# A change to a kernel

A Trainium2 kernel in raw Bass. Each change is traced through the code before it is run; then its result is given, and at the end why.

## The inputs

The reference program's inputs, by name, type and shape:

~~~text
r_dense_features: float32 [512, 128]
ids: int32 [512, 26]
tbl_0: float32 [125000, 128]
tbl_1: float32 [1000, 128]
tbl_2: float32 [1000, 128]
tbl_3: float32 [1250, 128]
tbl_4: float32 [1000, 128]
tbl_5: float32 [12500, 128]
tbl_6: float32 [12500, 128]
tbl_7: float32 [1250, 128]
tbl_8: float32 [12500, 128]
tbl_9: float32 [1000, 128]
tbl_10: float32 [1000, 128]
tbl_11: float32 [12500, 128]
tbl_12: float32 [12500, 128]
tbl_13: float32 [1000, 128]
tbl_14: float32 [1000, 128]
tbl_15: float32 [12500, 128]
tbl_16: float32 [1000, 128]
tbl_17: float32 [1000, 128]
tbl_18: float32 [12500, 128]
tbl_19: float32 [1250, 128]
tbl_20: float32 [12500, 128]
tbl_21: float32 [1250, 128]
tbl_22: float32 [12500, 128]
tbl_23: float32 [1000, 128]
tbl_24: float32 [1000, 128]
tbl_25: float32 [1000, 128]
W_top1: float32 [607, 512]
b_top1: float32 [512]
W_top2: float32 [512, 256]
b_top2: float32 [256]
W_top3: float32 [256, 1]
~~~

## The kernel

This version passes the check below.

~~~python
from contextlib import ExitStack
import concourse.bass as bass
from concourse import mybir
F32 = mybir.dt.float32
F16 = mybir.dt.float16
BF16 = mybir.dt.bfloat16
I32 = mybir.dt.int32
ALU = mybir.AluOpType
ACT = mybir.ActivationFunctionType
P = 128
Q = 32
PACK = 4
TABBUF = 3
ROWBUF = 3
WARM = 9
LOOKED_UP = (2, 3, 5, 10, 11)
GROUPS = ((0, 4, 4), (1, 6, 3), (6, 3, 2), (14, 1, 3), (17, 1, 4), (21, 1, 4), (25, 1, 2))
ORDER = (("gram", 0), ("gram", 1), ("group", 0), ("gram", 2), ("group", 1), ("gram", 3), ("group", 2),
         ("dense", 0), ("pairs", 0), ("pairs", 1), ("group", 3), ("pairs", 2), ("pairs", 3), ("pairs", 4),
         ("group", 4), ("pairs", 5), ("pairs", 6), ("group", 5), ("layer", 2), ("group", 6), ("layer", 3))
def dlrm_tower(nc, dense, ids, ids_T, tables, w1, b1, w2, b2, w3, out):
    B, D = dense.shape
    NT = len(tables)
    F = NT + 1
    T = B // P
    N1, N2 = w2.shape
    M1, M2 = N1 // P, N2 // P
    PAIRS = F * (F - 1) // 2
    NG = len(GROUPS)
    ZC = -(-(F - 1) // 4)
    U = len(LOOKED_UP)
    V = tables[LOOKED_UP[0] - 1].shape[0]
    VC = 8
    VP = V // VC
    VBITS = 11
    features = [[a + s * i for i in range(n)] for a, s, n in GROUPS]
    fetched = [f for group in features for f in group if f >= 1]
    assert M1 == 4 and M2 == 2 and D == P and B == T * P and F <= Q and w1.shape[0] == 2 * D + PAIRS
    assert sorted(fetched + list(LOOKED_UP)) == list(range(1, F))
    assert V == VC * VP and VP <= P and V <= 2 ** VBITS
    assert all(tables[f - 1].shape[0] == V for f in LOOKED_UP)
    assert [k for what, k in ORDER if what == "pairs"] == list(range(ZC))
    assert [k for what, k in ORDER if what == "group"] == list(range(NG))
    STEPS = 4
    NQ = P // (PACK * STEPS)
    def quads(c):
        return min(4, F - 1 - 4 * c)
    ctx = ExitStack()
    with ctx:
        def sb(name, shape, dt=F32):
            return ctx.enter_context(nc.sbuf_tensor(name, shape, dt))
        def ps(name, shape):
            return ctx.enter_context(nc.psum_tensor(name, shape, F32))
        def sem(name):
            return ctx.enter_context(nc.semaphore(name))
        ids_sb = sb("ids_sb", [P, T, NT], I32)
        dense_rows = sb("dense_rows", [P, T, D])
        rows = sb("rows", [P, ROWBUF, len(fetched), D])
        ident = sb("ident", [P, P])
        xT = sb("xT", [P, T, P, Q])
        z = sb("z", [P, ZC, B])
        w_pair = sb("w_pair", [P, ZC, N1])
        w_dense = sb("w_dense", [P, N1])
        w_dense2 = sb("w_dense2", [P, N1])
        w2_sb = sb("w2_sb", [P, M1, N2])
        w3_sb = sb("w3_sb", [P, M2])
        b1_sb = sb("b1_sb", [P, M1])
        b2_sb = sb("b2_sb", [P, M2])
        h1 = sb("h1", [P, M1, P])
        h2 = sb("h2", [P, M2, P])
        y = sb("y", [1, P, T])
        warm = sb("warm", [P, 2])
        warm_pe = sb("warm_pe", [P, 4 * P], BF16)
        row_id = sb("row_id", [VP, VC])
        ids_all = [sb(f"ids_all{i}", [VP, B], I32) for i in range(2)]
        ids_16 = [sb(f"ids_16{i}", [VP, B], F16) for i in range(2)]
        onehot = [sb(f"onehot{i}", [VP, VC, B], BF16) for i in range(2)]
        table = [sb(f"table{i}", [VP, VC, D]) for i in range(TABBUF)]
        rest = [sb(f"rest{i}", [VP, VC, D]) for i in range(2)]
        low = [sb(f"low{i}", [VP, VC, D], BF16) for i in range(2)]
        turned = [ps(f"turned{i}", [P, 4, P]) for i in range(2)]
        gram = [ps(f"gram{i}", [P, NQ, P]) for i in range(2)]
        mlp = [ps(f"mlp{e}", [P, 2, 2 * P]) for e in range(2)]
        H1 = M1 // 2
        ids_in = sem("ids_in")
        dense_in = sem("dense_in")
        small_in = sem("small_in")
        wd_in = sem("wd_in")
        pair_in = sem("pair_in")
        ids_all_in = [sem(f"ids_all_in{u}") for u in range(U)]
        table_in = [sem(f"table_in{u}") for u in range(U)]
        gathered = [[sem(f"gathered{t}_{k}") for k in range(NG)] for t in range(T)]
        warm_in = sem("warm_in")
        warm_pe_in = sem("warm_pe_in")
        ident_zero = sem("ident_zero")
        ident_ready = sem("ident_ready")
        row_id_ready = sem("row_id_ready")
        pair_zero = sem("pair_zero")
        pads_zero = sem("pads_zero")
        wd_ready = sem("wd_ready")
        ids_16_ready = sem("ids_16_ready")
        onehot_ready = sem("onehot_ready")
        rest_ready = sem("rest_ready")
        low_ready = sem("low_ready")
        lookup_ready = sem("lookup_ready")
        lookup_out = sem("lookup_out")
        turned_ready = sem("turned_ready")
        xt_act = sem("xt_act")
        xt_dve = sem("xt_dve")
        gram_ready = sem("gram_ready")
        z_act = sem("z_act")
        z_dve = sem("z_dve")
        p1_ready = [sem(f"p1_ready{e}") for e in range(2)]
        h1_act = sem("h1_act")
        h1_dve = sem("h1_dve")
        p2_ready = [sem(f"p2_ready{e}") for e in range(2)]
        h2_act = sem("h2_act")
        h2_dve = sem("h2_dve")
        p3_ready = sem("p3_ready")
        y_ready = sem("y_ready")
        out_done = sem("out_done")
        block = ctx.enter_context(nc.Block())
        @block.sync
        def _(sp):
            sp.dma_start(ids_sb[:, :, :], ids.rearrange("(p t) f -> p t f", t=T)).then_inc(ids_in, 16)
            sp.dma_start(dense_rows[:, :, :], dense.rearrange("(p t) d -> p t d", t=T)).then_inc(dense_in, 16)
            sp.dma_start(w_dense[:, :], w1[0:D, :]).then_inc(wd_in, 16)
            sp.dma_start(w_dense2[:, :], w1[D + PAIRS:2 * D + PAIRS, :]).then_inc(wd_in, 16)
            sp.wait_ge(pair_zero, 1)
            for g in range(F - 1):
                c, j = divmod(g, 4)
                first = D + g * (F - 1) - g * (g - 1) // 2
                sp.dma_start(w_pair[Q * j + g + 1:Q * j + F, c, :], w1[first:first + F - 1 - g, :]).then_inc(pair_in, 16)
            sp.dma_start(b1_sb[:, :], b1.rearrange("(p m) -> p m", m=M1)).then_inc(small_in, 16)
            sp.dma_start(b2_sb[:, :], b2.rearrange("(p m) -> p m", m=M2)).then_inc(small_in, 16)
            sp.dma_start(w3_sb[:, :], w3.rearrange("(p m) o -> p (m o)", m=M2)).then_inc(small_in, 16)
            sp.dma_start(w2_sb[:, :, :], w2.rearrange("(p m) n -> p m n", m=M1)).then_inc(small_in, 16)
            sp.wait_ge(y_ready, T)
            sp.dma_start(out.rearrange("b o -> o b"), y[:, :, :].rearrange("o p t -> o (p t)")).then_inc(out_done, 16)
            sp.wait_ge(out_done, 16)
        @block.gpsimd
        def _(pool):
            pool.memset(warm[:, 0:1], 0.0).then_inc(warm_in, 1)
            pool.iota(row_id[:, :], [[1, VC]], base=0, channel_multiplier=VC,
                      allow_small_or_imprecise_dtypes=True).then_inc(row_id_ready, 1)
            pool.memset(ident[:, :], 0.0).then_inc(ident_zero, 1)
            pool.wait_ge(ident_zero, 1)
            pool.affine_select(out=ident[:, :], in_=ident[:, :], compare_op=ALU.not_equal, fill=1.0,
                               base=0, pattern=[[-1, P]], channel_multiplier=1).then_inc(ident_ready, 1)
            pool.wait_ge(ids_in, 16)
            for t in range(T):
                if t >= ROWBUF:
                    pool.wait_ge(turned_ready, NG * (t - ROWBUF + 1))
                for i, f in enumerate(fetched):
                    k = next(k for k in range(NG) if f in features[k])
                    pool.indirect_dma_start(
                        rows[:, t % ROWBUF, i, :], None, tables[f - 1],
                        bass.IndirectOffsetOnAxis(ap=ids_sb[:, t, f - 1:f], axis=0),
                    ).then_inc(gathered[t][k], 16)
        def groups_after_part(u, n):
            first = 3 * U - (NG - 1)
            k = 3 * u + n - first
            return [k] * (k >= 0) + [NG - 1] * (k == NG - 2)
        def collect(eng, copy, t, k, done):
            i = t * NG + k
            a, s, n = GROUPS[k]
            eng.wait_ge(turned_ready, i + 1)
            copy(xT[:, t, :, a:a + s * (n - 1) + 1:s],
                 turned[i % 2][:, 0:n, :].rearrange("p f b -> p b f")).then_inc(done, 1)
        def regroup(eng, copy, t, m, samples, done):
            n = t * STEPS + m
            eng.wait_ge(gram_ready, n + 1)
            for s in samples:
                for j in range(4):
                    cs = sum(1 for c in range(ZC) if quads(c) > j)
                    at = (F - 1) * s + j
                    src = gram[n % 2][Q * s:Q * (s + 1), :, at:at + 4 * (cs - 1) + 1:4]
                    at = t * P + PACK * NQ * m + s
                    dst = z[Q * j:Q * (j + 1), 0:cs, at:at + PACK * (NQ - 1) + 1:PACK]
                    last = copy(dst, src.rearrange("p q c -> p c q"))
            last.then_inc(done, 1)
        @block.scalar
        def _(act):
            def copy(dst, src):
                return nc.scalar.activation(dst, src, ACT.Copy)
            def load_ids(u):
                f = LOOKED_UP[u]
                src = ids_T[f - 1:f, :]
                src = bass.AP(src.tensor, src.offset, [[0, VP], [1, B]])
                act.dma_start(ids_all[u % 2][:, :], src).then_inc(ids_all_in[u], 16)
            def load_table(u):
                src = tables[LOOKED_UP[u] - 1].rearrange("(p c) d -> p c d", c=VC)
                act.dma_start(table[u % TABBUF][:, :, :], src).then_inc(table_in[u], 16)
            def narrow_ids(u):
                act.wait_ge(ids_all_in[u], 16)
                if u >= 2:
                    act.wait_ge(onehot_ready, VC * (u - 1))
                copy(ids_16[u % 2][:, :], ids_all[u % 2][:, :]).then_inc(ids_16_ready, 1)
            load_ids(0)
            load_table(0)
            act.wait_ge(warm_in, 1)
            copy(warm[:, 1:2], warm[:, 0:1])
            load_ids(1)
            for u in range(1, TABBUF):
                load_table(u)
            for u in range(2):
                narrow_ids(u)
                if u + 2 < U:
                    act.wait_ge(ids_16_ready, u + 1)
                    load_ids(u + 2)
            for u in range(U):
                if u + 2 < U:
                    narrow_ids(u + 2)
                    if u + 4 < U:
                        act.wait_ge(ids_16_ready, u + 3)
                        load_ids(u + 4)
                for n in range(3):
                    if n == 2:
                        act.wait_ge(lookup_ready, u + 1)
                        if u + TABBUF < U:
                            load_table(u + TABBUF)
                        copy(xT[:, :, :, LOOKED_UP[u]].rearrange("d t p -> d p t"),
                             mlp[u % 2][:, :, :].rearrange("d a (p t) -> d (a p) t", t=T)).then_inc(lookup_out, 1)
                    for k in groups_after_part(u, n):
                        if k % 2 == 0:
                            collect(act, copy, 0, k, xt_act)
            for t in range(T):
                for what, k in ORDER:
                    if what == "gram":
                        regroup(act, copy, t, k, (2, 3), z_act)
                    elif what == "group" and t + 1 < T and ((t + 1) * NG + k) % 2 == 0:
                        collect(act, copy, t + 1, k, xt_act)
                    elif what == "pairs" and k == ZC - 1:
                        if t == 0:
                            act.wait_ge(small_in, 64)
                        act.wait_ge(p1_ready[1], t + 1)
                        for m in range(H1, M1):
                            last = nc.scalar.activation(h1[:, m, :], mlp[1][:, m - H1, 0:P], ACT.Relu,
                                                        bias=b1_sb[:, m:m + 1])
                        last.then_inc(h1_act, 1)
                    elif what == "layer" and k == 2:
                        act.wait_ge(p2_ready[1], t + 1)
                        nc.scalar.activation(h2[:, 1, :], mlp[1][:, 0, 0:P], ACT.Relu,
                                             bias=b2_sb[:, 1:2]).then_inc(h2_act, 1)
        @block.vector
        def _(dve):
            def copy(dst, src):
                return nc.vector.tensor_copy(dst, src)
            def make_onehot(u):
                dve.wait_ge(ids_16_ready, u + 1)
                if u >= 2:
                    dve.wait_ge(lookup_ready, u - 1)
                for c in range(VC):
                    nc.vector.tensor_scalar(onehot[u % 2][:, c, :], ids_16[u % 2][:, :], row_id[:, c:c + 1],
                                            None, ALU.is_equal).then_inc(onehot_ready, 1)
            def split_table(u):
                dve.wait_ge(table_in[u], 16)
                if u >= 2:
                    dve.wait_ge(lookup_ready, u - 1)
                a, r = table[u % TABBUF], rest[u % 2]
                nc.vector.tensor_tensor(r[:, :, :], a[:, :, :], upper(a), ALU.subtract).then_inc(rest_ready, 1)
                dve.wait_ge(rest_ready, u + 1)
                nc.vector.tensor_tensor(low[u % 2][:, :, :], r[:, :, :], upper(r), ALU.subtract).then_inc(low_ready, 1)
            nc.vector.memset(warm_pe[:, :], 0.0).then_inc(warm_pe_in, 1)
            nc.vector.memset(w_pair[:, :, :], 0.0).then_inc(pair_zero, 1)
            dve.wait_ge(row_id_ready, 1)
            for u in range(U):
                make_onehot(u)
                split_table(u)
            dve.wait_ge(wd_in, 32)
            nc.vector.tensor_tensor(w_dense[:, :], w_dense[:, :], w_dense2[:, :], ALU.add).then_inc(wd_ready, 1)
            for k in range(1, NG, 2):
                if k == NG - 2:
                    nc.vector.memset(xT[:, :, :, F:Q], 0.0).then_inc(pads_zero, 1)
                collect(dve, copy, 0, k, xt_dve)
            for t in range(T):
                for what, k in ORDER:
                    if what == "gram":
                        regroup(dve, copy, t, k, (0, 1), z_dve)
                    elif what == "group" and t + 1 < T and ((t + 1) * NG + k) % 2 == 1:
                        collect(dve, copy, t + 1, k, xt_dve)
                    elif what == "pairs" and k == ZC - 1:
                        if t == 0:
                            dve.wait_ge(small_in, 64)
                        dve.wait_ge(p1_ready[0], t + 1)
                        for m in range(H1):
                            last = nc.vector.tensor_scalar(h1[:, m, :], mlp[0][:, m, 0:P], b1_sb[:, m:m + 1], 0.0,
                                                           ALU.add, ALU.max)
                        last.then_inc(h1_dve, 1)
                    elif what == "layer" and k == 2:
                        dve.wait_ge(p2_ready[0], t + 1)
                        nc.vector.tensor_scalar(h2[:, 0, :], mlp[0][:, 0, 0:P], b2_sb[:, 0:1], 0.0,
                                                ALU.add, ALU.max).then_inc(h2_dve, 1)
                    elif what == "layer" and k == 3:
                        dve.wait_ge(p3_ready, t + 1)
                        nc.vector.tensor_copy(y[:, :, t], mlp[0][0:1, 1, 0:P]).then_inc(y_ready, 1)
        @block.tensor
        def _(pe):
            def lookup(u):
                pe.wait_ge(table_in[u], 16)
                if u >= 2:
                    pe.wait_ge(lookup_out, u - 1)
                parts = (upper(table[u % TABBUF]), upper(rest[u % 2]), low[u % 2][:, :, :])
                for n, part in enumerate(parts):
                    if n == 1:
                        pe.wait_ge(low_ready, u + 1)
                    for c in range(VC):
                        if n == 0:
                            pe.wait_ge(onehot_ready, VC * u + c + 1)
                        last = nc.tensor.matmul(mlp[u % 2][:, :, :].rearrange("p a b -> p (a b)"), part[:, c, :],
                                                onehot[u % 2][:, c, :], start=(n == 0 and c == 0),
                                                stop=(n == 2 and c == VC - 1))
                    if n == 2:
                        last.then_inc(lookup_ready, 1)
                    for k in groups_after_part(u, n):
                        transposes(0, k)
            def transposes(t, k):
                i = t * NG + k
                if i == 0:
                    pe.wait_ge(ident_ready, 1)
                    pe.wait_ge(dense_in, 16)
                pe.wait_ge(gathered[t][k], 16 * sum(1 for f in features[k] if f >= 1))
                if i >= 2:
                    pe.wait_ge(xt_dve if i % 2 else xt_act, i // 2)
                for n, f in enumerate(features[k]):
                    src = rows[:, t % ROWBUF, fetched.index(f), :] if f else dense_rows[:, t, :]
                    last = nc.tensor.transpose(turned[i % 2][:, n, :], src, ident[:, :])
                last.then_inc(turned_ready, 1)
            def grams(t, m):
                n = t * STEPS + m
                if n == 0:
                    pe.wait_ge(lookup_out, U)
                    pe.wait_ge(pads_zero, 1)
                if m == 0:
                    pe.wait_ge(xt_act, (NG * (t + 1) + 1) // 2)
                    pe.wait_ge(xt_dve, NG * (t + 1) // 2)
                if n >= 2:
                    pe.wait_ge(z_act, n - 1)
                    pe.wait_ge(z_dve, n - 1)
                for i in range(NQ):
                    at = PACK * (NQ * m + i)
                    four = xT[:, t, at:at + PACK, :]
                    last = nc.tensor.matmul(gram[n % 2][:, i, 0:PACK * (F - 1)].rearrange("p (s g) -> p s g", s=PACK),
                                            four.rearrange("p s f -> p (s f)"), four[:, :, 0:F - 1],
                                            start=True, stop=True)
                last.then_inc(gram_ready, 1)
            def layer1_dense(t):
                if t == 0:
                    pe.wait_ge(wd_ready, 1)
                else:
                    pe.wait_ge(y_ready, t)
                    pe.wait_ge(h2_act, t)
                for m in range(M1):
                    nc.tensor.matmul(mlp[m // H1][:, m % H1, 0:P], w_dense[:, m:N1:M1], xT[:, t, :, 0],
                                     start=(m % H1 == 0), stop=False, skip_group_check=True)
            def layer1_pairs(t, c):
                if c == 0:
                    if t == 0:
                        pe.wait_ge(pair_in, 16 * (F - 1))
                    pe.wait_ge(z_act, STEPS * (t + 1))
                    pe.wait_ge(z_dve, STEPS * (t + 1))
                rows_c = Q * quads(c)
                for m in range(M1):
                    last = nc.tensor.matmul(mlp[m // H1][:, m % H1, 0:P], w_pair[0:rows_c, c, m:N1:M1],
                                            z[0:rows_c, c, t * P:(t + 1) * P],
                                            start=False, stop=(c == ZC - 1), skip_group_check=True)
                    if c == ZC - 1 and m % H1 == H1 - 1:
                        last.then_inc(p1_ready[m // H1], 1)
            def layer2(t):
                if t == 0:
                    pe.wait_ge(small_in, 64)
                pe.wait_ge(h1_dve, t + 1)
                for m in range(M2):
                    for k in range(M1):
                        if m == 0 and k == H1:
                            pe.wait_ge(h1_act, t + 1)
                        last = nc.tensor.matmul(mlp[m][:, 0, 0:P], w2_sb[:, k, m:N2:M2], h1[:, k, :],
                                                start=(k == 0), stop=(k == M1 - 1))
                    last.then_inc(p2_ready[m], 1)
            def layer3(t):
                for k in range(M2):
                    pe.wait_ge(h2_act if k else h2_dve, t + 1)
                    last = nc.tensor.matmul(mlp[0][0:1, 1, 0:P], w3_sb[:, k:k + 1], h2[:, k, :],
                                            start=(k == 0), stop=(k == M2 - 1))
                last.then_inc(p3_ready, 1)
            pe.wait_ge(warm_pe_in, 1)
            for _ in range(WARM):
                nc.tensor.matmul(mlp[1][:, :, :].rearrange("p a b -> p (a b)"), warm_pe[:, 0:P], warm_pe[:, :],
                                 start=True, stop=True)
            for u in range(U):
                lookup(u)
            for t in range(T):
                for what, k in ORDER:
                    if what == "gram":
                        grams(t, k)
                    elif what == "dense":
                        layer1_dense(t)
                    elif what == "pairs":
                        layer1_pairs(t, k)
                    elif what == "layer":
                        (layer2 if k == 2 else layer3)(t)
                    elif t + 1 < T:
                        transposes(t + 1, k)
def upper(a):
    return a[:, :, :].bitcast(BF16).rearrange("p c (d h) -> p c d h", h=2)[:, :, :, 1]
_TABLES = [f"tbl_{i}" for i in range(26)]
_INS = ["r_dense_features", "ids", *_TABLES, "W_top1", "b_top1", "W_top2", "b_top2", "W_top3"]
def kernel(**inputs):
    import numpy as _np
    import concourse.bacc as _bacc
    from concourse import mybir as _mybir
    from concourse.bass_utils import run_bass_kernel_spmd as _run
    nc = _bacc.Bacc("TRN2", target_bir_lowering=False, num_devices=1)
    arrays, ap = {}, {}
    for name in _INS:
        a = _np.ascontiguousarray(inputs[name])
        arrays[f"in_{name}"] = a
        ap[name] = nc.dram_tensor(f"in_{name}", a.shape, _mybir.dt.from_np(a.dtype), kind="ExternalInput").ap()
    ids_T = _np.ascontiguousarray(_np.asarray(inputs["ids"]).T)
    arrays["in_ids_T"] = ids_T
    ap["ids_T"] = nc.dram_tensor("in_ids_T", ids_T.shape, _mybir.dt.from_np(ids_T.dtype), kind="ExternalInput").ap()
    batch = inputs["ids"].shape[0]
    out = nc.dram_tensor("out_y", (batch, 1), _mybir.dt.float32, kind="ExternalOutput").ap()
    dlrm_tower(nc, ap["r_dense_features"], ap["ids"], ap["ids_T"], [ap[n] for n in _TABLES], ap["W_top1"], ap["b_top1"],
               ap["W_top2"], ap["b_top2"], ap["W_top3"], out)
    r = _run(nc, [arrays], core_ids=[0])
    return r.results[0]["out_y"]
~~~

## The check

Each version is built for the chip and then run in the instruction-level simulator with its race detector on. The run must end, and the outputs must be finite and agree with the reference within bounds. A version can fail by a data race, a semaphore race, a deadlock, NaN or inf, wrong values, a read of memory that it has not written, or a refusal by the build. The simulator fills memory that was never written with NaN and refuses most reads of bytes that still belong to an earlier tile.

## Change 1, to the kernel above

~~~diff
--- before.py
+++ after.py
@@ -2,6 +2,7 @@
 import concourse.bass as bass
 from concourse import mybir
 F32 = mybir.dt.float32
+F32R = mybir.dt.float32r
 F16 = mybir.dt.float16
 BF16 = mybir.dt.bfloat16
 I32 = mybir.dt.int32
@@ -12,12 +13,12 @@
 PACK = 4
 TABBUF = 3
 ROWBUF = 3
-WARM = 9
-LOOKED_UP = (2, 3, 5, 10, 11)
-GROUPS = ((0, 4, 4), (1, 6, 3), (6, 3, 2), (14, 1, 3), (17, 1, 4), (21, 1, 4), (25, 1, 2))
+WARM = 12
+LOOKED_UP = (2, 3, 5, 10, 11, 14, 15)
+GROUPS = ((0, 4, 4), (1, 6, 3), (6, 3, 2), (16, 1, 4), (20, 1, 4), (24, 1, 3))
 ORDER = (("gram", 0), ("gram", 1), ("group", 0), ("gram", 2), ("group", 1), ("gram", 3), ("group", 2),
-         ("dense", 0), ("pairs", 0), ("pairs", 1), ("group", 3), ("pairs", 2), ("pairs", 3), ("pairs", 4),
-         ("group", 4), ("pairs", 5), ("pairs", 6), ("group", 5), ("layer", 2), ("group", 6), ("layer", 3))
+         ("dense", 0), ("pairs", 0), ("pairs", 1), ("group", 3), ("pairs", 2), ("pairs", 3),
+         ("group", 4), ("layer", 2), ("group", 5), ("layer", 3))
 def dlrm_tower(nc, dense, ids, ids_T, tables, w1, b1, w2, b2, w3, out):
     B, D = dense.shape
     NT = len(tables)
@@ -27,7 +28,9 @@
     M1, M2 = N1 // P, N2 // P
     PAIRS = F * (F - 1) // 2
     NG = len(GROUPS)
-    ZC = -(-(F - 1) // 4)
+    BLOCKS = -(-F // 4)
+    ZC = (BLOCKS + 1) // 2
+    MOVED = BLOCKS - ZC
     U = len(LOOKED_UP)
     V = tables[LOOKED_UP[0] - 1].shape[0]
     VC = 8
@@ -39,12 +42,13 @@
     assert sorted(fetched + list(LOOKED_UP)) == list(range(1, F))
     assert V == VC * VP and VP <= P and V <= 2 ** VBITS
     assert all(tables[f - 1].shape[0] == V for f in LOOKED_UP)
+    assert BLOCKS == 7 and ZC == 4
     assert [k for what, k in ORDER if what == "pairs"] == list(range(ZC))
     assert [k for what, k in ORDER if what == "group"] == list(range(NG))
     STEPS = 4
     NQ = P // (PACK * STEPS)
-    def quads(c):
-        return min(4, F - 1 - 4 * c)
+    def slot(b, c):
+        return c if c < ZC else c - MOVED if b < MOVED else c - ZC
     ctx = ExitStack()
     with ctx:
         def sb(name, shape, dt=F32):
@@ -58,7 +62,10 @@
         rows = sb("rows", [P, ROWBUF, len(fetched), D])
         ident = sb("ident", [P, P])
         xT = sb("xT", [P, T, P, Q])
-        z = sb("z", [P, ZC, B])
+        z = sb("z", [P, 2, BLOCKS, P])
+        low_rows = sb("low_rows", [P, MOVED])
+        high_rows = sb("high_rows", [P, MOVED])
+        ones = sb("ones", [P, MOVED])
         w_pair = sb("w_pair", [P, ZC, N1])
         w_dense = sb("w_dense", [P, N1])
         w_dense2 = sb("w_dense2", [P, N1])
@@ -74,10 +81,10 @@
         row_id = sb("row_id", [VP, VC])
         ids_all = [sb(f"ids_all{i}", [VP, B], I32) for i in range(2)]
         ids_16 = [sb(f"ids_16{i}", [VP, B], F16) for i in range(2)]
-        onehot = [sb(f"onehot{i}", [VP, VC, B], BF16) for i in range(2)]
+        onehot = [sb(f"onehot{i}", [VP, VC, B], F32R) for i in range(2)]
         table = [sb(f"table{i}", [VP, VC, D]) for i in range(TABBUF)]
-        rest = [sb(f"rest{i}", [VP, VC, D]) for i in range(2)]
-        low = [sb(f"low{i}", [VP, VC, D], BF16) for i in range(2)]
+        high = [sb(f"high{i}", [VP, VC, D], F32R) for i in range(2)]
+        low = [sb(f"low{i}", [VP, VC, D], F32R) for i in range(2)]
         turned = [ps(f"turned{i}", [P, 4, P]) for i in range(2)]
         gram = [ps(f"gram{i}", [P, NQ, P]) for i in range(2)]
         mlp = [ps(f"mlp{e}", [P, 2, 2 * P]) for e in range(2)]
@@ -100,7 +107,7 @@
         wd_ready = sem("wd_ready")
         ids_16_ready = sem("ids_16_ready")
         onehot_ready = sem("onehot_ready")
-        rest_ready = sem("rest_ready")
+        high_ready = sem("high_ready")
         low_ready = sem("low_ready")
         lookup_ready = sem("lookup_ready")
         lookup_out = sem("lookup_out")
@@ -110,6 +117,10 @@
         gram_ready = sem("gram_ready")
         z_act = sem("z_act")
         z_dve = sem("z_dve")
+        z_low_rows = sem("z_low_rows")
+        z_ready = sem("z_ready")
+        ones_ready = sem("ones_ready")
+        masks_ready = sem("masks_ready")
         p1_ready = [sem(f"p1_ready{e}") for e in range(2)]
         h1_act = sem("h1_act")
         h1_dve = sem("h1_dve")
@@ -120,6 +131,9 @@
         y_ready = sem("y_ready")
         out_done = sem("out_done")
         block = ctx.enter_context(nc.Block())
+        def pair_row(a, b):
+            return D + a * (F - 1) - a * (a - 1) // 2 + b - a - 1
+        pair_loads = F - 1 + sum(BLOCKS - ZC - b for b in range(MOVED)) * 4
         @block.sync
         def _(sp):
             sp.dma_start(ids_sb[:, :, :], ids.rearrange("(p t) f -> p t f", t=T)).then_inc(ids_in, 16)
@@ -129,8 +143,16 @@
             sp.wait_ge(pair_zero, 1)
             for g in range(F - 1):
                 c, j = divmod(g, 4)
-                first = D + g * (F - 1) - g * (g - 1) // 2
-                sp.dma_start(w_pair[Q * j + g + 1:Q * j + F, c, :], w1[first:first + F - 1 - g, :]).then_inc(pair_in, 16)
+                n = min(4 * (c + ZC), F) - g - 1
+                first = pair_row(g, g + 1)
+                sp.dma_start(w_pair[Q * j + g + 1:Q * j + g + 1 + n, slot(c, c), :], w1[first:first + n, :])\
+                    .then_inc(pair_in, 16)
+            for f in range(4 * MOVED):
+                b = f // 4
+                for c, n in [(c, min(4, F - 4 * c)) for c in range(b + ZC, BLOCKS)]:
+                    first = pair_row(f, 4 * c)
+                    sp.dma_start(w_pair[f:f + Q * (n - 1) + 1:Q, slot(b, c), :], w1[first:first + n, :])\
+                        .then_inc(pair_in, 16)
             sp.dma_start(b1_sb[:, :], b1.rearrange("(p m) -> p m", m=M1)).then_inc(small_in, 16)
             sp.dma_start(b2_sb[:, :], b2.rearrange("(p m) -> p m", m=M2)).then_inc(small_in, 16)
             sp.dma_start(w3_sb[:, :], w3.rearrange("(p m) o -> p (m o)", m=M2)).then_inc(small_in, 16)
@@ -147,6 +169,14 @@
             pool.wait_ge(ident_zero, 1)
             pool.affine_select(out=ident[:, :], in_=ident[:, :], compare_op=ALU.not_equal, fill=1.0,
                                base=0, pattern=[[-1, P]], channel_multiplier=1).then_inc(ident_ready, 1)
+            pool.memset(ones[:, :], 1.0).then_inc(ones_ready, 1)
+            pool.wait_ge(ones_ready, 1)
+            for j in range(4):
+                rows_j = slice(Q * j, Q * (j + 1))
+                pool.affine_select(out=low_rows[rows_j, :], in_=ones[rows_j, :], compare_op=ALU.is_gt, fill=0.0,
+                                   base=4, pattern=[[4, MOVED]], channel_multiplier=-1).then_inc(masks_ready, 1)
+                pool.affine_select(out=high_rows[rows_j, :], in_=ones[rows_j, :], compare_op=ALU.is_ge, fill=0.0,
+                                   base=-4 * ZC, pattern=[[-4, MOVED]], channel_multiplier=1).then_inc(masks_ready, 1)
             pool.wait_ge(ids_in, 16)
             for t in range(T):
                 if t >= ROWBUF:
@@ -158,8 +188,8 @@
                         bass.IndirectOffsetOnAxis(ap=ids_sb[:, t, f - 1:f], axis=0),
                     ).then_inc(gathered[t][k], 16)
         def groups_after_part(u, n):
-            first = 3 * U - (NG - 1)
-            k = 3 * u + n - first
+            first = 2 * U - (NG - 1)
+            k = 2 * u + n - first
             return [k] * (k >= 0) + [NG - 1] * (k == NG - 2)
         def collect(eng, copy, t, k, done):
             i = t * NG + k
@@ -169,14 +199,15 @@
                  turned[i % 2][:, 0:n, :].rearrange("p f b -> p b f")).then_inc(done, 1)
         def regroup(eng, copy, t, m, samples, done):
             n = t * STEPS + m
+            if t >= 2 and m == 0:
+                eng.wait_ge(p1_ready[1], t - 1)
             eng.wait_ge(gram_ready, n + 1)
             for s in samples:
                 for j in range(4):
-                    cs = sum(1 for c in range(ZC) if quads(c) > j)
-                    at = (F - 1) * s + j
-                    src = gram[n % 2][Q * s:Q * (s + 1), :, at:at + 4 * (cs - 1) + 1:4]
-                    at = t * P + PACK * NQ * m + s
-                    dst = z[Q * j:Q * (j + 1), 0:cs, at:at + PACK * (NQ - 1) + 1:PACK]
+                    at = 4 * BLOCKS * s + j
+                    src = gram[n % 2][Q * s:Q * (s + 1), :, at:at + 4 * (BLOCKS - 1) + 1:4]
+                    at = PACK * NQ * m + s
+                    dst = z[Q * j:Q * (j + 1), t % 2, :, at:at + PACK * (NQ - 1) + 1:PACK]
                     last = copy(dst, src.rearrange("p q c -> p c q"))
             last.then_inc(done, 1)
         @block.scalar
@@ -196,6 +227,11 @@
                 if u >= 2:
                     act.wait_ge(onehot_ready, VC * (u - 1))
                 copy(ids_16[u % 2][:, :], ids_all[u % 2][:, :]).then_inc(ids_16_ready, 1)
+            def round_table(u):
+                act.wait_ge(table_in[u], 16)
+                if u >= 2:
+                    act.wait_ge(lookup_ready, u - 1)
+                copy(high[u % 2][:, :, :], table[u % TABBUF][:, :, :]).then_inc(high_ready, 1)
             load_ids(0)
             load_table(0)
             act.wait_ge(warm_in, 1)
@@ -205,6 +241,7 @@
                 load_table(u)
             for u in range(2):
                 narrow_ids(u)
+                round_table(u)
                 if u + 2 < U:
                     act.wait_ge(ids_16_ready, u + 1)
                     load_ids(u + 2)
@@ -214,13 +251,17 @@
                     if u + 4 < U:
                         act.wait_ge(ids_16_ready, u + 3)
                         load_ids(u + 4)
-                for n in range(3):
-                    if n == 2:
+                for n in range(2):
+                    if n == 1:
+                        if u + TABBUF < U:
+                            act.wait_ge(high_ready, u + 1)
+                            act.wait_ge(low_ready, u + 1)
+                            load_table(u + TABBUF)
                         act.wait_ge(lookup_ready, u + 1)
-                        if u + TABBUF < U:
-                            load_table(u + TABBUF)
                         copy(xT[:, :, :, LOOKED_UP[u]].rearrange("d t p -> d p t"),
                              mlp[u % 2][:, :, :].rearrange("d a (p t) -> d (a p) t", t=T)).then_inc(lookup_out, 1)
+                        if u + 2 < U:
+                            round_table(u + 2)
                     for k in groups_after_part(u, n):
                         if k % 2 == 0:
                             collect(act, copy, 0, k, xt_act)
@@ -254,13 +295,23 @@
                     nc.vector.tensor_scalar(onehot[u % 2][:, c, :], ids_16[u % 2][:, :], row_id[:, c:c + 1],
                                             None, ALU.is_equal).then_inc(onehot_ready, 1)
             def split_table(u):
-                dve.wait_ge(table_in[u], 16)
+                dve.wait_ge(high_ready, u + 1)
                 if u >= 2:
                     dve.wait_ge(lookup_ready, u - 1)
-                a, r = table[u % TABBUF], rest[u % 2]
-                nc.vector.tensor_tensor(r[:, :, :], a[:, :, :], upper(a), ALU.subtract).then_inc(rest_ready, 1)
-                dve.wait_ge(rest_ready, u + 1)
-                nc.vector.tensor_tensor(low[u % 2][:, :, :], r[:, :, :], upper(r), ALU.subtract).then_inc(low_ready, 1)
+                nc.vector.tensor_tensor(low[u % 2][:, :, :], table[u % TABBUF][:, :, :],
+                                        high[u % 2][:, :, :].bitcast(F32), ALU.subtract).then_inc(low_ready, 1)
+            def merge(t, m):
+                n = t * STEPS + m
+                samples = slice(PACK * NQ * m, PACK * NQ * (m + 1))
+                moved = z[:, t % 2, ZC:BLOCKS, samples]
+                dve.wait_ge(z_dve, n + 1)
+                dve.wait_ge(z_act, n + 1)
+                nc.vector.copy_predicated(z[:, t % 2, ZC - MOVED:ZC, samples], each(low_rows), moved)\
+                    .then_inc(z_low_rows, 1)
+                dve.wait_ge(z_low_rows, n + 1)
+                nc.vector.copy_predicated(z[:, t % 2, 0:MOVED, samples], each(high_rows), moved).then_inc(z_ready, 1)
+            def each(mask):
+                return mask[:, :].bitcast(I32).rearrange("p (i o) -> p i o", o=1).broadcast_to([P, MOVED, PACK * NQ])
             nc.vector.memset(warm_pe[:, :], 0.0).then_inc(warm_pe_in, 1)
             nc.vector.memset(w_pair[:, :, :], 0.0).then_inc(pair_zero, 1)
             dve.wait_ge(row_id_ready, 1)
@@ -270,13 +321,15 @@
             dve.wait_ge(wd_in, 32)
             nc.vector.tensor_tensor(w_dense[:, :], w_dense[:, :], w_dense2[:, :], ALU.add).then_inc(wd_ready, 1)
             for k in range(1, NG, 2):
-                if k == NG - 2:
+                collect(dve, copy, 0, k, xt_dve)
+                if k == 1:
                     nc.vector.memset(xT[:, :, :, F:Q], 0.0).then_inc(pads_zero, 1)
-                collect(dve, copy, 0, k, xt_dve)
+            dve.wait_ge(masks_ready, 8)
             for t in range(T):
                 for what, k in ORDER:
                     if what == "gram":
                         regroup(dve, copy, t, k, (0, 1), z_dve)
+                        merge(t, k)
                     elif what == "group" and t + 1 < T and ((t + 1) * NG + k) % 2 == 1:
                         collect(dve, copy, t + 1, k, xt_dve)
                     elif what == "pairs" and k == ZC - 1:
@@ -297,11 +350,10 @@
         @block.tensor
         def _(pe):
             def lookup(u):
-                pe.wait_ge(table_in[u], 16)
+                pe.wait_ge(high_ready, u + 1)
                 if u >= 2:
                     pe.wait_ge(lookup_out, u - 1)
-                parts = (upper(table[u % TABBUF]), upper(rest[u % 2]), low[u % 2][:, :, :])
-                for n, part in enumerate(parts):
+                for n, part in enumerate((high[u % 2], low[u % 2])):
                     if n == 1:
                         pe.wait_ge(low_ready, u + 1)
                     for c in range(VC):
@@ -309,8 +361,8 @@
                             pe.wait_ge(onehot_ready, VC * u + c + 1)
                         last = nc.tensor.matmul(mlp[u % 2][:, :, :].rearrange("p a b -> p (a b)"), part[:, c, :],
                                                 onehot[u % 2][:, c, :], start=(n == 0 and c == 0),
-                                                stop=(n == 2 and c == VC - 1))
-                    if n == 2:
+                                                stop=(n == 1 and c == VC - 1))
+                    if n == 1:
                         last.then_inc(lookup_ready, 1)
                     for k in groups_after_part(u, n):
                         transposes(0, k)
@@ -340,8 +392,8 @@
                 for i in range(NQ):
                     at = PACK * (NQ * m + i)
                     four = xT[:, t, at:at + PACK, :]
-                    last = nc.tensor.matmul(gram[n % 2][:, i, 0:PACK * (F - 1)].rearrange("p (s g) -> p s g", s=PACK),
-                                            four.rearrange("p s f -> p (s f)"), four[:, :, 0:F - 1],
+                    last = nc.tensor.matmul(gram[n % 2][:, i, 0:PACK * 4 * BLOCKS].rearrange("p (s g) -> p s g", s=PACK),
+                                            four.rearrange("p s f -> p (s f)"), four[:, :, 0:4 * BLOCKS],
                                             start=True, stop=True)
                 last.then_inc(gram_ready, 1)
             def layer1_dense(t):
@@ -356,13 +408,11 @@
             def layer1_pairs(t, c):
                 if c == 0:
                     if t == 0:
-                        pe.wait_ge(pair_in, 16 * (F - 1))
-                    pe.wait_ge(z_act, STEPS * (t + 1))
-                    pe.wait_ge(z_dve, STEPS * (t + 1))
-                rows_c = Q * quads(c)
+                        pe.wait_ge(pair_in, 16 * pair_loads)
+                    pe.wait_ge(z_ready, STEPS * (t + 1))
                 for m in range(M1):
-                    last = nc.tensor.matmul(mlp[m // H1][:, m % H1, 0:P], w_pair[0:rows_c, c, m:N1:M1],
-                                            z[0:rows_c, c, t * P:(t + 1) * P],
+                    last = nc.tensor.matmul(mlp[m // H1][:, m % H1, 0:P], w_pair[:, c, m:N1:M1],
+                                            z[:, t % 2, c, :],
                                             start=False, stop=(c == ZC - 1), skip_group_check=True)
                     if c == ZC - 1 and m % H1 == H1 - 1:
                         last.then_inc(p1_ready[m // H1], 1)
@@ -401,8 +451,6 @@
                         (layer2 if k == 2 else layer3)(t)
                     elif t + 1 < T:
                         transposes(t + 1, k)
-def upper(a):
-    return a[:, :, :].bitcast(BF16).rearrange("p c (d h) -> p c d h", h=2)[:, :, :, 1]
 _TABLES = [f"tbl_{i}" for i in range(26)]
 _INS = ["r_dense_features", "ids", *_TABLES, "W_top1", "b_top1", "W_top2", "b_top2", "W_top3"]
 def kernel(**inputs):
~~~

### Trace

1. The diff, hunk by hunk.
- Constants: `F32R` added, `WARM` 9→12, seven `LOOKED_UP`, six `GROUPS`, shorter `ORDER`.
- Sizes: `BLOCKS`, `ZC`, `MOVED`, `slot`; `quads` goes.
- Buffers: `z` becomes [P,2,7,P]; `low_rows`, `high_rows`, `ones` new; `onehot`, `high`, `low` are F32R; `rest` goes.
- Semaphores: `high_ready` replaces `rest_ready`; `z_low_rows`, `z_ready`, `ones_ready`, `masks_ready` new.
- SP: `w_pair` loads split, `pair_loads` counted.
- Pool: masks from `affine_select`.
- `groups_after_part`: two parts per lookup.
- `regroup`: all seven blocks, a wait on `p1_ready[1]`.
- ACT: `round_table`, `load_table` moved.
- DVE: one subtract in `split_table`, `merge`, pads memset moved.
- PE: two-part lookup, 28-column grams, pairs from `z_ready`; `upper` removed.

2. Constants. B fills `mlp`'s 512 columns, so T=4, F=27, N1=512, N2=256. The groups give 0,4,8,12; 1,7,13; 6,9; 16–19; 20–23; 24–26. That is 19 fetched features plus dense; with seven looked up, 1..26 is covered once. `BLOCKS`=7, `ZC`=4, `MOVED`=3. `ORDER` lists pairs 0..3 and groups 0..5, so every assert holds.

3. Space, per partition. `xT` 65536, `onehot` 32768, `rows` 3·19·512=29184, `high`+`low` 16384, `table` 12288, `w_pair` 8192, `z` 7168; the rest is about 23.5 KB. The total is about 195,000 bytes, under the roughly 208 KiB that the Trainium skill's SBUF page gives as usable. PSUM is unchanged: `turned` 2 banks, `gram` 4, `mlp` 2. A gram row uses 112 of 128 columns.

4. Are the F32R operands legal? Both matmul operands, `part` and `onehot`, are F32R. ACT's Copy writes `high`, DVE's subtract writes `low`, and the comparison writes `onehot`, each under an F32R output, so no unrounded fp32 bits are relabelled. The subtract reads `high` through `bitcast(F32)` at equal width. Output is 512 fp32 columns, one bank. `high` holds the rounded value and `low` the rounded remainder, while `onehot` is exactly 0 or 1, so the sum keeps close to fp32. No fault found.

5. Table buffers. For u=0 ACT issues `load_table(3)` into slot 0 after `high_ready`≥1 and `low_ready`≥1: ACT's read and DVE's read have ended. PE no longer reads `table`. `round_table(2)` overwrites `high[0]` after `lookup_ready`≥1; PE waited `low_ready` first, so DVE's read of `high[0]` is ordered too. `split_table(2)` overwrites `low[0]` after `lookup_ready`≥1. At u=6 neither load nor round runs. DVE's own read of `table` follows `high_ready`, set after ACT waited `table_in[u]`. Closed.

6. Can ACT's early `low_ready` wait hang? At u=0 it needs DVE's `make_onehot(0)` and `split_table(0)`, which need `ids_16_ready`≥1 and `high_ready`≥1, both done in ACT's prologue. At u=3, `split_table(3)` needs `high_ready`≥4, from `round_table(3)` in trip 1, and `lookup_ready`≥2. `narrow_ids(5)` there needs `onehot_ready`≥32, that is `make_onehot(3)`, which needs `ids_16_ready`≥4, from `narrow_ids(3)` in trip 1, and `lookup_ready`≥2. All look backward. Closed by `round_table(u + 2)` coming two trips ahead.

7. Transposes inside the lookups. `first`=14−5=9, so k=2u+n−9: k=0 at (4,1), 1 at (5,0), 2 at (5,1), 3 at (6,0), 4 and 5 at (6,1). PE's k=3 waits `xt_dve`≥1. DVE collects k=1 only after `split_table(6)`, which needs `high_ready`≥7 (ACT, trip 4) and `lookup_ready`≥5. Neither needs transpose 3. k=5 waits `xt_dve`≥2, from collecting k=3. k=2 and k=4 wait `xt_act`, met in ACT's trips 4 and 5. With NG=6 the parity of i is that of k; before grams(t) the waits are 3(t+1) on each side, matching three collects per engine. Closed.

8. Gram extraction. Columns for sample s start at 28s. The slice from 28s+j, step 4, gives seven elements ending at 28s+j+24, at most 111. Destination samples run 32m+s step 4, eight of them. So z[32j+f, buffer, c, sample] holds pair (f,4c+j). Column 27 and rows 27..31 come from zeroed pads; `grams` waits `pads_zero` at n=0. All of `z` that a `merge` touches is written before it.

9. Packing. `low_rows` keeps p<4+4i, and `high_rows` p≥16+4i, within each 32-row slice. That requires the partition index to count from the slice; the unchanged base across j is consistent with this, but the Trainium skill does not say.
Low copy: slot i+1 takes block 4+i on rows f<4(i+1). Slot i+1's own useful rows start at 4(i+1)+1, so nothing is lost. High copy: slot i takes block 4+i on rows f≥16+4i; the own rows of slot i stop at 4(i+4)−1. Disjoint.

10. Weights against that. For g=0, n=15: rows 1..15 into slot 0. For g=12, n=14: rows 13..26 into slot 3. For g=16, slot 0, rows 17..26. For g=25, n=1, row 26 of quadrant 1 in slot 2. Moved: f=0 loads c=4,5,6 into slots 1,2,3; f=11 loads c=6, n=3, partitions 11,43,75, slot 3. Each partition 32j+f matches `z`. Dim 0 carries the step of 32, and the exact-one-row rule concerns compute engines; for DMA the skill likewise takes partitions from dim 0. The count is 26+(3+2+1)·4=50, equal to 26+12+8+4. PE waits 800. The zero memset precedes through `pair_zero`.

11. `merge` ordering. It waits `z_dve` and `z_act` at n+1, then the low copy, then `z_low_rows`≥n+1 before the overlapping high copy. Source blocks 4..6 never meet destinations 0..3. Masks are nonzero int32 patterns of 1.0 in SBUF, with all operands starting at partition 0. `masks_ready`≥8 covers eight selects, which follow `ones_ready`. PE waits `z_ready`≥4(t+1), which carries ACT's writes through DVE's wait.

12. Reuse of `z`. At t=2 both engines wait `p1_ready[1]`≥1, put on the last matmul (m=3, c=3) of tile 0. The TensorE page says matmuls complete in program order, so all reads of buffer 0 have ended. At t=3 the wait is 2. Closed.

13. New cycle through `merge`? DVE waits for ACT's `regroup` of the same n; ACT's earlier items follow the same `ORDER` and need earlier collects and grams and, from tile 1 on, the previous tile's pairs and layer 2. PE's grams(n) need z counts n−1. Group 4 before layer 2 waits on collecting group 2, earlier in every stream. Shared `gram` banks are still read by quadrant: DVE 0,1 and ACT 2,3. Closed.

14. Leftovers: no use of `upper`, `rest` or `quads` remains, and `rest_ready` went with its wait. The twelve warm matmuls write `mlp[1]` ahead of lookup 1 on the same engine.

15. Weighing. No order, count or shape failed. The riskiest new access is the in-place predicated merge of `z` with double buffering, closed by `z_low_rows`, `z_ready` and `p1_ready[1]`≥t−1. What remains is the slice-relative index in `affine_select` and builder rules on F32R and predicated operands. The forecast is a pass.

Verdict before the run: it passes the check (chance of passing: 82 in 100).

### Result

The version failed with a data race.

~~~text
RaceCondition: Serialization hazard (Pool instruction with Q7 core 0 reading SBUF partitions 32-47 then Pool instruction with Q7 core 2 reading SBUF partitions 32-47): the earlier instruction is Pool instruction #14 and engine Pool is only synchronized with Pool instructions through #10 when the current instruction issues; two Q7 cores both reading, or both writing, the same 16 SBUF partitions at the same time can corrupt data and hang the Pool engine (seen on trn2 hardware). Make the Pool engine wait for the earlier instruction's completion before it issues the current one.
Earlier instruction:
I-128 :  PL TensorScalarAffineSelect out=[dt.float32@high_rows_set+96:[[3, 32], [1, 3]]] in=[R[Pool_zero], dt.float32@ones_set+96:[[3, 32], [1, 3]]] base=-16 pattern=[[-4, 3]] channel_multiplier=1 compare_op=AluOpType.is_ge fill_value=nan  update:S[masks_ready]++1
Current instruction:
I-136 :  PL DMACopy out=[dt.float32@rows_set:[[7296, 128], [1, 128]]] in=[dt.float32@in_tbl_3_set:[[128, 1250], [1, 128]], dt.int32@ids_sb_set+3:[[104, 128], [1, 1]], R[Pool_last_index_134]] queue=qPoolDynamic mode=Copy oob_is_err=True cce_op=AluOpType.bypass single_packet=False ant_dge_precooked=False  update:S[gathered0_0]+=16
~~~

## Trying a fix

The message pairs a Pool select on `high_rows` with a Pool gather reading `ids_sb`. Each mask row holds 3 elements, so +96 starts at partition 32: this is the j=1 select. Q7 cores count from the operand's start, so its core 0 takes partitions 32-47. The gather spans 128 partitions, where core 2 takes them. Pool waited `ones_ready` before the added selects, but only `ids_in` after them; the message puts its synchronization through #10, short of #14. The added slices `rows_j` for j=1, 2, 3 all shift cores this way. Pool must wait for all 4·2=8 selects before its gathers. One wait after the loop does that. The selects need none between them: each j owns separate partitions, and both selects of one j use one core mapping. Earlier Pool work precedes `ones_ready`.

~~~diff
--- before.py
+++ after.py
@@ -178,4 +178,5 @@
                 pool.affine_select(out=high_rows[rows_j, :], in_=ones[rows_j, :], compare_op=ALU.is_ge, fill=0.0,
                                    base=-4 * ZC, pattern=[[-4, MOVED]], channel_multiplier=1).then_inc(masks_ready, 1)
+            pool.wait_ge(masks_ready, 8)
             pool.wait_ge(ids_in, 16)
             for t in range(T):
~~~

The eight increments come only from the selects, so the wait at 8 orders every one before the first gather, including the shifted slices. They depend only on `ones_ready`, already passed, so no cycle arises, and no space is added. DVE's wait at 8 still holds. The hidden risks are later races around `z`, the slice-relative mask index and the F32R results, none of which the stopped run confirms. The recounted orders and shapes favour a pass. Chance of passing: 88 in 100.

The patched version passed the check.

The run confirms that the added wait closes the reported pair and that no second fault was hidden in this check; the patched version was not run on a chip. The patch cures the fault: Pool now waits for all eight selects before its first gather. It gives up the overlap of those selects with the gathers, and keeps the whole change. No other place needs mending in the printed code.

## Why change 1 failed

The deciding rule is in the message: two Q7 cores must not both read, or both write, the same 16 partitions unordered. The Trainium skill's GPSIMD page says that consecutive Pool instructions are no barrier between cores. Before the change, the `ident` select and the gathers both started at partition 0, so each core kept its partitions. A chip can be harmed too: the message reports corruption and hangs on trn2 hardware.

The trace in hindsight. Step 11 closed the masks with "`masks_ready`≥8 covers eight selects, which follow `ones_ready`". That covers the consumer, DVE, and the selects' input. No step asked what Pool issues next: step 9 read the selects only for their mask values, and step 14 looked only at leftovers and the warm matmuls.

It was assumed that queue order on Pool suffices. The GPSIMD page's warning about consecutive Pool instructions would have raised the question.

The mask and packing result of step 9 and the `merge` ordering of step 11 hold, and the patched version passed with both unchanged. Step 15's "No order, count or shape failed" is false as to order. Its list that begins "What remains is" is false too, since it leaves out the order between the selects and the gathers on Pool.

To carry over. When a change adds or moves Pool instructions and their operands and those of the Pool instructions before and after do not all start at the same partition, work out which Q7 core touches which 16 partitions there and in the Pool instructions before and after, an indirect DMA's offset read included.
